# A change to a kernel

A Trainium2 kernel in raw Bass for eight cores. Each change is traced through the code before it is run; then its result is given, and at the end why.

## The inputs

From the reference program:

~~~python
kernel_name = 'mk_prb_d1_jaxref_2048_7d9f79'
def setup_inputs(seed: int = 0):
    np.random.seed(seed)
    _w = jnp.asarray
    def _L0_attn_setup():
        import jax, jax.numpy as jnp
        import numpy as np
        C = 8.0
        B, S, D = (4, 4096, 2048)
        key = jax.random.key(seed)
        k1, k2, k3, k4 = jax.random.split(key, 4)
        x = jax.random.normal(k1, (B, S, D), dtype=jnp.float32)
        std = 1.0 / np.sqrt(D)
        Wa = jax.random.normal(k2, (D, D), dtype=jnp.float32) * std
        Wx = jax.random.normal(k3, (D, D), dtype=jnp.float32) * std
        ba = jnp.zeros((D,), dtype=jnp.float32)
        bx = jnp.zeros((D,), dtype=jnp.float32)
        u = jax.random.uniform(k4, (D,), minval=0.9, maxval=0.999, dtype=jnp.float32)
        Lam = -jnp.log(u ** (-1.0 / C) - 1.0)
        return {'x': x, 'Wa': Wa, 'Wx': Wx, 'ba': ba, 'bx': bx, 'Lam': Lam}
    _L0_attn_in = _L0_attn_setup()
    def _L0_ffn_setup():
        import jax, jax.numpy as jnp
        import numpy as np
        RANK = 64
        SCALING = 1.0 / RANK
        TEMPERATURE = 1.0
        key = jax.random.key(seed)
        k_x, k_a, k_b, k_w = jax.random.split(key, 4)
        B_, S, D = (4, 2048, 2048)
        E, R, O = (8, RANK, 2048)
        x = jax.random.normal(k_x, (B_, S, D), dtype=jnp.float32)
        A = jax.random.normal(k_a, (E, R, D), dtype=jnp.float32) * (1.0 / np.sqrt(D))
        Bw = jax.random.normal(k_b, (E, O, R), dtype=jnp.float32) * 0.02
        Wr = jax.random.normal(k_w, (E, D), dtype=jnp.float32) * (1.0 / np.sqrt(D))
        br = jnp.zeros((E,), dtype=jnp.float32)
        return {'x': x, 'A': A, 'B': Bw, 'Wr': Wr, 'br': br}
    _L0_ffn_in = _L0_ffn_setup()
    _d = {
        "L0_attn_x": _L0_attn_in["x"],
        "L0_attn_Wa": _L0_attn_in["Wa"],
        "L0_attn_Wx": _L0_attn_in["Wx"],
        "L0_attn_ba": _L0_attn_in["ba"],
        "L0_attn_bx": _L0_attn_in["bx"],
        "L0_attn_Lam": _L0_attn_in["Lam"],
        "L0_ffn_A": _L0_ffn_in["A"],
        "L0_ffn_B": _L0_ffn_in["B"],
        "L0_ffn_Wr": _L0_ffn_in["Wr"],
        "L0_ffn_br": _L0_ffn_in["br"],
    }
    _x0 = _d["L0_attn_x"]
    _d["L0_attn_x"] = jax.random.normal(jax.random.fold_in(jax.random.key(seed), 1), (8, 2048, 2048), dtype=_x0.dtype)
    del _x0
    return _d
~~~

## The kernel

This version passes the check below. Parts that the changes do not touch are left out, as marked.

~~~python
import numpy as np
from contextlib import ExitStack
import concourse.bass as bass
import concourse.mybir as mybir
from concourse.bass_utils import run_bass_kernel_spmd
F32 = mybir.dt.float32
BF16 = mybir.dt.bfloat16
F16 = mybir.dt.float16
AF = mybir.ActivationFunctionType
ALU = mybir.AluOpType
AX = mybir.AxisListType.X
S = 2048
D = 2048
EPS = 1e-5
XS = 128.0
class Sem:
    def __init__(self, handle, name, marks, known):
        self.h = handle
        self.n = 0
        self.known = known
        self.at = marks.setdefault(name, {})
    def up(self, *key, by=1):
        self.n += by
        self.at[key] = self.n
        return self.h
    def __getitem__(self, key):
        key = key if isinstance(key, tuple) else (key,)
        return self, self.at[key] if self.known else self.at.get(key, 0)
class Eng:
    def __init__(self, e):
        self.e = e
        self.met = {}
    def wait_ge(self, *marks):
        for sem, v in marks:
            if self.met.get(id(sem), 0) < v:
                self.met[id(sem)] = v
                self.e.wait_ge(sem.h, v)
UNITS = 16
NR = 4
LA = 3
EU = (-2, -1)
XCOMBO = {"P1": 0, "P6": 1, "P7": 2, "P4": 3, "P2": 4, "P5": 5, "P3": 6}
SOURCE = {"P1": "A11", "P2": "A12", "P6": "S2", "P5": "S1", "P7": "S3",
          "P3": "S4", "P4": "A22"}
XD, WB, YB0 = 16, 6, 7
MADE = {"T1": (5, (("B12", 1), (0, -1))), "T3": (2, ((6, 1), ("B12", -1))),
        "T2": (1, ((2, 1), (0, 1))), "X3": (3, ((4, 1), (1, -1)))}
def items():
    out = [(0, u, n) for n in ("P1", "P2") for u in EU]
    for c in range(2):
        out += [(c, u, n) for n in ("P6", "P5", "P7", "P3", "P4") for u in EU]
        out += [(c, 0, "P1"), (c, 0, "P2")]
        for u in range(UNITS):
            y, last = u % 2 == 1, u == UNITS - 1
            out.append((c, u, "P6"))
            out += [(c, u, "H0")] if y else []
            out.append((c, u, "P5"))
            out += [(c, u, "H1")] if y else []
            out.append((c, u, "P7"))
            out += [(c, u, "H2")] if y else []
            out += [] if last else [(c, u + 1, "P1")]
            out += [(c, u, "H3")] if y else []
            out.append((c, u, "P3"))
            out += [(1, -2, "P1")] if last and c == 0 else []
            out.append((c, u, "P4"))
            if not last:
                out.append((c, u + 1, "P2"))
            elif c == 0:
                out += [(1, -2, "P2"), (1, -1, "P1"), (1, -1, "P2")]
    return out
ITEMS = items()
NP = len(ITEMS)
AT = {it: q for q, it in enumerate(ITEMS)}
# ... lines 74 to 92 left out
ROLE = roles()
GATED = [(0, 0), (0, 1), (1, 0), (1, 1), (0, 2), (0, 3), (1, 2), (1, 3)]
SPLITS = ((0, (0, 4)), (3, (6,)), (0, (5, 3)), (2, (2, 1)))
def extras():
    before, after = {}, {}
    def put(where, q, *step):
        where.setdefault(q, []).append(step)
    for c in range(2):
        put(before, AT[c, -1, "P7"], "router", c, 0)
        put(before, AT[c, -1, "P3"], "gates", c, 0)
        put(before, AT[c, -2, "P4"], "router", c, 1)
        q = AT[c, 0, "P1"]
        put(before, q, "gates", c, 1)
        for n in range(8):
            put(after, q + n - 1, "rows", c, n)
            put(before, q + n, "gated", c, n)
        for hp in range(8):
            put(after, AT[c, 2 * hp, "P6"], "bt load", c, hp)
    q = AT[0, 1, "P1"]
    for n in range(32):
        put(before, q + n * 6 // 7, "later load", n)
        put(after, q + n * 6 // 7 + 1, "later sum", n)
    put(after, q + 28, "roots")
    for hh, q in ((0, q + 29), (1, q + 79)):
        put(after, q, "diagonals", hh)
        put(before, q + 1, "spread", hh, 0)
        put(before, q + 2, "spread", hh, 1)
        put(before, q + 3, "land", 8 * hh)
        for kt in range(8):
            r, s = q + 5 + 6 * kt, 8 * hh + kt
            for k in range(4):
                put(after, r + k, "build", s, k)
            put(before, r + 2, "keep", s, 0)
            put(before, r + 2, "keep", s, 1)
            put(before, r + 4, "keep", s, 2)
            put(before, r + 4, "keep", s, 3)
            if kt < 7:
                put(before, r + 4, "land", s + 1)
    last = UNITS - 1
    for name, parts in (("P1", ((0, 0),)), ("P2", ((4, 0),)), ("P6", ((1, 0), (1, 1))),
                        ("P5", ((5, 0),)), ("H1", ((0, 1), (5, 1))), ("P7", ((2, 0), (2, 1))),
                        ("H2", ((4, 1),)), ("P3", ((6, 0), (6, 1))), ("P4", ((3, 0), (3, 1)))):
        for j, h in parts:
            put(after, AT[0, last, name] + 1, "reload", j, h)
    return before, after
def plan():
    steps = []
    add = steps.append
    before, after = extras()
    def item(q, combine=True, prep=True):
        if combine:
            add(("combine", q + LA + 1))
        steps.extend(before.get(q, ()))
        add(("product", q))
        if prep:
            add(("prep", q + LA))
        steps.extend(after.get(q, ()))
        add(("post", q))
    add(("constants",))
    for tb in range(2):
        for n in range(XD):
            add(("x load", tb, n))
    for name in ("A11", "A12"):
        for u in EU:
            add(("load", 0, u, name))
    for u in EU:
        for name in ("A21", "A22"):
            add(("load", 0, u, name))
    add(("mean", 0))
    for n in range(XD):
        add(("centre", 0, n))
    add(("scale", 0))
    add(("mean", 1))
    for kt in range(8):
        add(("norm", 0, kt))
    for n in range(XD):
        add(("centre", 1, n))
    add(("prep", 0))
    for kt in range(8, 16):
        add(("norm", 0, kt))
    add(("prep", 1))
    add(("scale", 1))
    add(("norm", 1, 0))
    add(("norm", 1, 8))
    item(0, False, False)
    add(("prep", 2))
    item(1, False, False)
    for kt in range(9):
        if kt < 7:
            add(("norm", 1, kt + 1))
            add(("norm", 1, kt + 9))
        for name, k in (("T1", kt), ("T2", kt - 1), ("T3", kt), ("X3", kt - 1)):
            if 0 <= k < 8:
                add(("made", name, k))
        if kt == 2:
            add(("prep", 3))
        if kt == 4:
            add(("combine", 4))
        if kt == 6:
            add(("combine", 5))
            add(("prep", 4))
    item(2, False)
    for q in range(3, NP):
        item(q)
    return steps
def program(marks, known):
    nc = bass.Bass("TRN2", target_bir_lowering=False)
    def din(name, shape, dt=F32):
        return nc.dram_tensor(name, shape, dt, kind="ExternalInput").ap()
    xin = din("x", [S, D])
    xT = din("xT", [D, S])
    wu = din("wu", [18, 4, 128, 1024])
# ... lines 205 to 213 left out
    out = nc.dram_tensor("out", [D, S], F32, kind="ExternalOutput").ap()
    hgd = nc.dram_tensor("hgd", [2, 4, 128, 2048], BF16, kind="Internal").ap()
    xd = nc.dram_tensor("xd", [7, 128, 8, 2, 512], F16, kind="Internal").ap()
    top = ExitStack()
    def sem(name):
        return Sem(top.enter_context(nc.semaphore(name)), name, marks, known)
    def sb(name, shape, dt=F32):
        return top.enter_context(nc.sbuf_tensor(name, shape, dt))
    ident = sb("identf", [128, 128])
    ones = sb("onesf", [128, 128])
# ... lines 224 to 249 left out
    ring = [sb(f"ring{j}", [128, 2048], BF16) for j in range(NR)]
# ... lines 251 to 255 left out
    bank = [top.enter_context(nc.psum_tensor(f"pb{j}", [128, 512], F32))
            for j in range(8)]
    cst_in = sem("cst_in")
# ... lines 259 to 261 left out
    x_in = [[sem(f"x_in{tb}_{n}") for n in range(16)] for tb in range(2)]
# ... lines 263 to 271 left out
    pe_stat, pe_made, pe_spread, pe_gate, pe_prod, pe_y = (
        sem(n) for n in ("pe_stat", "pe_made", "pe_spread", "pe_gate", "pe_prod", "pe_y"))
    act_x, act_g, act_w, act_r = (sem(n) for n in ("act_x", "act_g", "act_w", "act_r"))
    pool_x, pool_g, pool_w = (sem(n) for n in ("pool_x", "pool_g", "pool_w"))
    dve_s, dve_x, dve_g, dve_w, dve_r = (
        sem(n) for n in ("dve_s", "dve_x", "dve_g", "dve_w", "dve_r"))
    steps = plan()
    def ks(kt):
        return slice(kt * 128, kt * 128 + 128)
    def tcols(c, tb):
        return slice(c * 1024 + tb * 512, c * 1024 + tb * 512 + 512)
    def half(t, j):
        return t[:, j * 512:j * 512 + 512]
    def xc(j, kt, lo=False):
        o = kt * 1024 + (512 if lo else 0)
        return xs[j][:, o:o + 512]
    def x32(j, kt):
        return xs[j][:, kt * 1024:kt * 1024 + 1024].bitcast(F32)
    def source(tb, n):
        return ch[n][:] if tb else x32(1 if n < 8 else 3, n % 8)
    wb = [w[:] for w in wf] + [aux[:], btb[:].bitcast(F32)]
    auxh = [half(aux, o) for o in range(2)]
    T = [half(pa, i) for i in range(5)]
    BMT = T[0]
    DIAG = [[pa[:, 512 + 512 * w + 128 * i:640 + 512 * w + 128 * i] for i in range(4)]
            for w in range(2)]
    LT = [pa[:, 512 + 256 * i:768 + 256 * i] for i in range(4)]
    PAIR = [pa[:, 1536 + 512 * i:2048 + 512 * i].bitcast(F16).rearrange(
        "p (s w n) -> p s w n", s=2, w=2) for i in range(2)]
    sign16 = T[4].bitcast(BF16)
    SIGN = {1: sign16[:, 256:384], -1: sign16[:, 384:512]}
    MB, VB, TMPB = (4, 6), (5, 7), (4, 6, 5)
    RB, GB = (4, 5), (6, 7)
    C_, SCB, YB = 3, 2, (4, 5, 6, 7)
    S1B, S2B, XSB = ch[0], ch[1], ch[13]
    AB, IB, SB = [ch[j] for j in (2, 3, 4, 5)], [ch[j] for j in (6, 6, 7, 8)], ch[9:13]
    HT = {(0, 0): T[0], (1, 0): T[1], (0, 1): T[2], (1, 1): T[3], (2, 1): ch[6][:],
          (3, 1): ch[7][:], (2, 0): ch[8][:], (3, 0): ch[9][:]}
    LG, GX = (ch[10], ch[11]), (ch[12], ch[13])
    SG = [ch[14][:].bitcast(BF16), ch[15][:].bitcast(BF16)]
    def rt(c, hp, blk):
        j = blk if c or hp == 7 else blk % 2
        return (ch[14][:], ch[15][:], T[3], T[4])[j], rt_in[j]
    def rt_before(c, hp, blk):
        if hp == 0 and c == 0:
            return gating_done(0)
        if hp == 0:
            return gating_done(1)
        if c == 0 and hp == 7 and blk >= 2:
            return kept(15)
        return (dve_r["out", c, hp - 1, blk if c else 2 + blk % 2],)
    def wr_view(o):
        return bass.AP(wrhl, o, [[512, 128], [32, 16], [1, 8]])
    wr_src = bass.AP(pa, 4 * 512, [[2816, 128], [8, 16], [1, 8]])
    def tiles(first, step, n=2):
        return bass.AP(pa, 512 + 256 * first, [[2816, 128], [256 * step, n], [1, 256]])
    all_tiles = bass.AP(pa, 512, [[2816, 128], [512, 2], [256, 2], [1, 256]])
    all_means = bass.AP(pa, 0, [[2816, 128], [256, 2], [0, 2], [1, 256]])
    all_scales = bass.AP(bank[SCB], 0, [[512, 128], [256, 2], [0, 2], [1, 256]])
    def split_source(m):
        first, slots = SPLITS[m]
        return tiles(first, 1, len(slots))
    def split_into(m, w):
        return PAIR[m % 2][:, 0:len(SPLITS[m][1]), w, :]
    def kept(s):
        return [pair_out[m % 2][n][s, m] for m in (2, 3) for n in range(2)]
    def g4(t):
        return bass.AP(t, 0, [[32, 128], [8, 4], [1, 8]])
    def g4b(t):
        return bass.AP(t, 0, [[4, 128], [1, 4], [0, 8]])
    def g4s(t, o):
        return bass.AP(t, o, [[32, 128], [8, 4]])
    def hilo(q):
        r = ring[q % NR]
        return r[:, 0:1024], r[:, 1024:2048]
    def split_of(c, j, kt):
        if c:
            return (slot_in[j][kt // 4][j],)
        return act_x["hi", j, kt], (pool_x if j in (0, 4, 6, "B12") else dve_x)["lo", j, kt]
    def weight_of(q):
        return act_w["hi", q], pool_w["lo", q]
    def used(q):
        return (pe_y if ITEMS[q][2][0] == "H" else pe_prod)[q]
    def gating_done(c):
        return (act_g["hi", c, 7], pool_g["lo", c, 7], hg_out[0][c, 6], hg_out[1][c, 7],
                pe_gate["rows", c, 7], dve_g["gated", c, 7])
    def before(c, hp):
        return (c, hp - 1) if hp else (c - 1, 7)
    def weight_source(c, u, name):
        src = SOURCE[name]
        if src[0] == "A":
            again = u < 0 and src == "A22"
            return (wb_in[ROLE[c, u][src]]["again" if again else src, c, u],)
        return (dve_w[src, c, u],)
    NAME = {j: name for name, j in XCOMBO.items()}
    def sync_program(sync):
        q = Eng(sync)
        def load(c, u, name, key=None):
            r = ROLE[c, u][name]
            blk = ("A11", "A12", "A21", "A22").index(name)
            sync.dma_start(wb[r], wu[u + 2, blk]).then_inc(
                wb_in[r].up(key or name, c, u, by=16), 16)
        def residual(c, hp, blk):
            t, t_in = rt(c, hp, blk)
            sync.dma_start(t, xT[ks(hp + 8 * (blk // 2)), tcols(c, blk % 2)]).then_inc(
                t_in.up(c, hp, blk, by=16), 16)
        def store(c, hp, blk):
            q.wait_ge(dve_r["out", c, hp, blk])
            sync.dma_start(out[ks(hp + 8 * (blk // 2)), tcols(c, blk % 2)],
                           SB[blk][:]).then_inc(y_out[blk].up(c, hp, by=16), 16)
        def prep(i):
            if i >= NP:
                return
            c, u, name = ITEMS[i]
            n, s, last = u + 1, i % NR, u == UNITS - 1
            if name[0] == "H":
                kb = int(name[1])
                q.wait_ge(used(i - NR), *[hg_out[m % 2][c, m] for m in range(8)
                                          if GATED[m][1] == kb])
                sync.dma_start(ring[s][:], hgd[c, kb]).then_inc(hg_in[s].up(i, by=16), 16)
            elif u < 0:
                if name == "P5":
                    q.wait_ge(*weight_of(i))
                    load(c, u, "A22", "again")
                elif name == "P7":
                    q.wait_ge(*weight_of(i))
                    load(c, 0, "A21" if n == 0 else "A12")
                elif name == "P3" and n < 0:
                    q.wait_ge(*weight_of(i))
                    load(c, 0, "A22")
                elif name == "P3":
                    q.wait_ge(*weight_of(AT[c, -1, "P6"]), dve_w["S4", c, -1])
                    load(c, 0, "A11")
            elif last and c == 1:
# ... lines 406 to 409 left out
            elif name == "P5":
                q.wait_ge(*weight_of(i))
                load(1, -2, "A12") if last else load(c, n, "A11")
            elif name == "P7":
                q.wait_ge(dve_w["S3", c, u], dve_w["S2", c, u], *weight_of(AT[c, u, "P1"]))
                load(1, -1, "A11") if last else load(c, n, "A12")
                q.wait_ge(*weight_of(i))
                load(1, -1, "A12") if last else load(c, n, "A21")
            elif name == "P3":
                q.wait_ge(dve_w["S4", c, u], *weight_of(AT[c, u, "P6"]))
                load(1, -2, "A21") if last else load(c, n, "A22")
                if last:
                    q.wait_ge(*weight_of(i))
                    load(1, -2, "A22")
            elif name == "P4" and last:
                q.wait_ge(*weight_of(i))
                load(1, -1, "A21")
        def post(i):
            c, u, name = ITEMS[i]
            hp, last = u // 2, u == UNITS - 1
# ... lines 430 to 523 left out
    def tensor_program(tensor):
# ... lines 525 to 541 left out
        def y(i):
# ... lines 543 to 546 left out
            for o in range(2):
# ... lines 548 to 550 left out
                for tb in range(2):
# ... lines 552 to 562 left out
                    if kb == 3:
                        mm.then_inc(pe_y.up("y", c, hp, blk), 1)
            if kb == 3:
                pe_y.at[i,] = pe_y.n
            else:
                mm.then_inc(pe_y.up(i), 1)
        def bank_before(c, u, name):
            if name == "P6":
# ... lines 571 to 587 left out
            return dve_r["add", c, u - 1, "P3"] if name == "P2" else dve_r["add", c, u, "P2"]
        def product(i):
            c, u, name = ITEMS[i]
            if name[0] == "H":
# ... lines 592 to 599 left out
            j = XCOMBO[name]
            q.wait_ge(*weight_of(i))
            free = bank_before(c, u, name)
            if free:
                q.wait_ge(free)
            for kt in range(8):
                q.wait_ge(*split_of(c, j, kt))
                for n, (w, lo_x) in enumerate(((hi, False), (hi, True), (lo, False))):
                    mm = tensor.matmul(bank[b][:], w[:, ks(kt)], xc(j, kt, lo_x),
                                       start=(start and kt == 0 and n == 0),
                                       stop=(stop and kt == 7 and n == 2),
                                       skip_group_check=True)
            mm.then_inc(pe_prod.up(i), 1)
        made, earlier_made = 0, {}
        for step in steps:
            k, a = step[0], step[1:]
            if k == "mean":
                tb = a[0]
                q.wait_ge(cst_in["ones"])
                for n in range(XD):
                    q.wait_ge(x_in[tb][n]["x"])
                    mm = tensor.matmul(bank[MB[tb]][:], ones[:], source(tb, n), start=(n == 0),
                                       stop=(n == XD - 1), skip_group_check=True)
                mm.then_inc(pe_stat.up("mean", tb), 1)
            elif k == "centre":
                tb, n = a
                q.wait_ge(act_x["square", tb, n])
                tensor.matmul(bank[VB[tb]][:], ones[:], T[n % 4], start=(n == 0),
                              stop=(n == XD - 1), skip_group_check=True).then_inc(
                    pe_stat.up("square", tb, n), 1)
            elif k == "made":
                name, kt = a
                b = TMPB[made % 3]
                if made < 3:
                    q.wait_ge((dve_x["centred", 0, 15], dve_x["centred", 1, 15],
                               dve_x["norm", 0, 15])[made], dve_x["signs"])
                else:
                    q.wait_ge(*earlier_made[made % 3])
                j, terms = MADE[name]
                for n, (src, sign) in enumerate(terms):
                    q.wait_ge(*split_of(0, src, kt))
                    s = 1 if src == "B12" else src
                    for lo in (False, True):
                        mm = tensor.matmul(bank[b][:], SIGN[sign], xc(s, kt, lo),
                                           start=(n == 0 and not lo),
                                           stop=(n == len(terms) - 1 and lo),
                                           skip_group_check=True)
                mm.then_inc(pe_made.up(name, kt), 1)
                earlier_made[made % 3] = split_of(0, j, kt)
                made += 1
            elif k == "spread":
                hh, w = a
                q.wait_ge(dve_x["diagonals", hh], cst_in["ones"])
                if w:
                    q.wait_ge(act_x["spread", hh])
                else:
                    q.wait_ge(dve_x["n", 7] if hh else dve_r["add", 0, -2, "P3"])
                for i in range(4):
                    mm = tensor.matmul(bank[SCB][:, ks(i)], ones[:], DIAG[w][i],
                                       start=True, stop=True, skip_group_check=True)
                mm.then_inc(pe_spread.up(hh, w), 1)
            elif k == "router":
                router(*a)
            elif k == "gates":
# ... lines 664 to 667 left out
                for j in range(4):
                    mm = tensor.matmul(bank[GB[tb]][:, j * 8:j * 8 + 8], LG[tb][:, ks(j)],
                                       selr[:], start=True, stop=True, skip_group_check=True)
                mm.then_inc(pe_gate.up("logits", c, tb), 1)
            elif k == "gated":
                c, n = a
                q.wait_ge(dve_g["rows", c, n])
                q.wait_ge(dve_g["gated", c, n - 2] if n > 1 else dve_g["lt", c, n])
                for j in range(4):
                    mm = tensor.matmul(bank[GB[n % 2]][:, ks(j)], GX[n % 2][:, ks(j)], ident[:],
                                       start=True, stop=True, skip_group_check=True)
                mm.then_inc(pe_gate.up("rows", c, n), 1)
            elif k == "product":
                product(*a)
    def scalar_program(scalar):
        q = Eng(scalar)
        def split(j, kt, src):
            scalar.activation(xc(1 if j == "B12" else j, kt), src, AF.Copy).then_inc(
                act_x.up("hi", j, kt), 1)
        def sig(c, u, blk, src, bias, ht):
            dst = (IB if u % 2 else AB)[blk]
            scalar.activation(dst[:], src, AF.Sigmoid, bias=bias[:, ht:ht + 1],
                              scale=1.0 / XS).then_inc(act_r.up("sig", c, u, blk), 1)
        def copy(i):
            c, u, name = ITEMS[i]
            q.wait_ge(pe_prod[i])
            if u < 0:
# ... lines 695 to 702 left out
                elif name == "P4":
                    q.wait_ge(*split_of(0, 3, 7))
            else:
                dst, v, last = {"P1": (S1B, u - 1, "P7"), "P6": (S2B, u - 1, "P3"),
# ... lines 707 to 710 left out
                elif c:
                    q.wait_ge(dve_r["add", 0, 15, last])
            scalar.activation(dst, bank[u % 2][:], AF.Copy).then_inc(
                act_r.up("copy", c, u, name), 1)
        def post(i):
            c, u, name = ITEMS[i]
            if name in ("P1", "P6", "P7") or (u < 0 and name == "P4"):
# ... lines 718 to 749 left out
            if not isx and name in ("P5", "P3"):
# ... lines 751 to 754 left out
                else:
                    q.wait_ge(*weight_of(AT[c, -1, "P4"]))
                scalar.activation(btb[:, o * 1024:o * 1024 + 512], auxh[o], AF.Copy).then_inc(
                    act_w.up("bt", c, hp, o), 1)
            if name == "P4":
# ... lines 760 to 771 left out
        def pair(s, m):
            q.wait_ge(dve_x[("n", s) if m < 2 else ("X3", s)])
            if m > 1:
                q.wait_ge(*[pair_out[m % 2][n][s, m - 2] for n in range(len(SPLITS[m - 2][1]))])
            elif s:
                q.wait_ge(*[pair_out[m][n][s - 1, m + 2] for n in range(2)])
            scalar.activation(split_into(m, 0), split_source(m), AF.Copy).then_inc(
                act_x.up("pair", s, m), 1)
        made = 0
        for step in steps:
            k, a = step[0], step[1:]
            if k == "constants":
# ... lines 784 to 789 left out
                q.wait_ge(act_x["e"])
                scalar.activation(lam[:], cng[:], AF.Ln, bias=1.0).then_inc(act_x.up("ln"), 1)
                q.wait_ge(act_x["ln"])
                scalar.activation(cng[:], lam[:], AF.Copy, scale=-8.0).then_inc(
                    act_x.up("decay"), 1)
                q.wait_ge(wr_in["wr"], dve_x["router zero"])
                scalar.activation(wr_view(0), wr_src, AF.Copy).then_inc(act_x.up("router"), 1)
            elif k == "centre":
                tb, n = a
                q.wait_ge(dve_x["centred", tb, n])
                if n >= 4:
                    q.wait_ge(pe_stat["square", tb, n - 4])
                elif tb:
                    q.wait_ge(pe_stat["square", 0, 12 + n])
                scalar.activation(T[n % 4], source(tb, n), AF.Square).then_inc(
                    act_x.up("square", tb, n), 1)
            elif k == "scale":
                tb = a[0]
                q.wait_ge(pe_stat["square", tb, XD - 1], dve_x["eps"])
                scalar.activation(bank[VB[tb]][:], bank[VB[tb]][:], AF.Sqrt,
                                  bias=epsb[:, 1:2], scale=1.0 / XS ** 2).then_inc(
                    act_x.up("root", tb), 1)
            elif k == "norm":
                tb, n = a
                q.wait_ge(dve_x["norm", tb, n])
                kt = n % 8
                if tb == 1 and n < 8:
                    q.wait_ge(*split_of(0, 0, kt))
                split((0 if n < 8 else 4) if tb == 0 else ("B12" if n < 8 else 6), kt,
                      source(tb, n))
            elif k == "made":
                name, kt = a
                j = MADE[name][0]
                q.wait_ge(pe_made[name, kt])
                if name == "X3":
                    q.wait_ge(*split_of(0, 4, kt))
                split(j, kt, bank[TMPB[made % 3]][:])
                made += 1
            elif k == "roots":
# ... lines 829 to 833 left out
            elif k == "spread":
                hh, w = a
                if w == 0:
                    q.wait_ge(pe_spread[hh, 0])
                    if hh:
                        q.wait_ge(dve_x["n", 7])
                    scalar.activation(BMT, bank[SCB][:], AF.Copy).then_inc(
                        act_x.up("spread", hh), 1)
            elif k == "build":
# ... lines 843 to 849 left out
            elif k == "router":
# ... lines 851 to 854 left out
                else:
                    q.wait_ge(*split_of(0, 3, 7))
                scalar.activation(LG[tb][:], bank[RB[tb]][:], AF.Copy).then_inc(
                    act_g.up("logits", c, tb), 1)
            elif k == "gates":
# ... lines 860 to 890 left out
    def vector_program(vector):
        q = Eng(vector)
        def add(i):
            c, u, name = ITEMS[i]
            if u < 0:
                e = u + 2
                t = {"P2": T[e], "P7": ch[6 + e][:], "P3": T[2 + e]}[name]
                q.wait_ge(pe_prod[AT[c, u, "P5"] if name == "P7" else i],
                          act_r["copy", c, u, {"P2": "P1", "P7": "P7", "P3": "P6"}[name]])
                vector.tensor_tensor(t, t, bank[2 + e][:], ALU.add).then_inc(
                    dve_r.up("add", c, u, name), 1)
                return
            isx = u % 2
            s, b, blk = {"P2": (S1B, C_, 0), "P7": (S1B, C_, 3), "P3": (S2B, C_, 1)}[name]
            dst = (IB if isx else AB)[blk]
            hp = u // 2
            q.wait_ge(pe_prod[AT[c, u, "P5"] if name == "P7" else i],
                      act_r["copy", c, u, {"P2": "P1", "P7": "P7", "P3": "P6"}[name]])
            if isx and hp == 0:
                q.wait_ge(*gating_done(c))
            if isx and name == "P3":
                q.wait_ge(dve_r["scan", c, hp, 0])
            elif hp > 0 or c:
                q.wait_ge(dve_r["scan", *before(c, hp), 1 if isx and name == "P2" else blk])
            vector.tensor_tensor(dst[:], s[:], bank[b][:], ALU.add).then_inc(
                dve_r.up("add", c, u, name), 1)
# ... lines 917 to 961 left out
        def finish(c, hp, blk):
            sf = SB[blk]
            t, t_in = rt(c, hp, blk)
            q.wait_ge(pe_y["y", c, hp, blk], dve_r["scan", c, hp, blk | 1])
            if blk % 2 and c == 0:
                q.wait_ge(dve_r["carry", hp + 8 * (blk // 2)])
            vector.tensor_tensor(sf[:], sf[:], bank[YB[blk]][:], ALU.add).then_inc(
                dve_r.up("y", c, hp, blk), 1)
            q.wait_ge(dve_r["y", c, hp, blk], t_in[c, hp, blk])
            vector.tensor_tensor(sf[:], sf[:], t, ALU.add).then_inc(
                dve_r.up("out", c, hp, blk), 1)
        def post(i):
            c, u, name = ITEMS[i]
            hp, isx = u // 2, u % 2
# ... lines 976 to 1008 left out
        def combine(i):
            if i >= NP:
                return
            c, u, name = ITEMS[i]
            r = ROLE[c, u]
            a11, a12, a21, a22, s1, s2 = (
                wb[r[n]] for n in ("A11", "A12", "A21", "A22", "S1", "S2"))
            def s3():
                q.wait_ge(dve_w["S1", c, u], wb_in[r["A11"]]["A11", c, u])
                vector.tensor_tensor(a21, a11, a21, ALU.subtract).then_inc(
                    dve_w.up("S3", c, u), 1)
            if name == "P6":
                q.wait_ge(wb_in[r["A21"]]["A21", c, u], wb_in[r["A22"]]["A22", c, u])
                if u > 0:
                    q.wait_ge(*weight_of(AT[c, u - 1, "P3"]))
                elif u == 0:
                    q.wait_ge(*weight_of(AT[c, -1, "P3"]))
                vector.tensor_tensor(s1, a21, a22, ALU.add).then_inc(
                    dve_w.up("S1", c, u), 1)
                if u < 0:
                    s3()
                    q.wait_ge(dve_w["S3", c, u], *weight_of(AT[c, u, "P1"]))
                elif u > 0:
                    q.wait_ge(*weight_of(AT[c, u - 1, "P4"]))
                else:
                    q.wait_ge(*weight_of(AT[c, -2, "P4"]))
                q.wait_ge(dve_w["S1", c, u], wb_in[r["A11"]]["A11", c, u])
                vector.tensor_tensor(s2, s1, a11, ALU.subtract).then_inc(
                    dve_w.up("S2", c, u), 1)
            elif name == "P7" and u >= 0:
                s3()
            elif name == "P3":
                q.wait_ge(dve_w["S2", c, u], *weight_of(AT[c, u, "P2"]))
                vector.tensor_tensor(a12, a12, s2, ALU.subtract).then_inc(
                    dve_w.up("S4", c, u), 1)
        def build(s, kk):
            if kk == 0:
                hh = s // 8
                q.wait_ge(land_in[0]["land", s], land_in[1]["land", s], act_x["spread", hh])
                vector.tensor_tensor(all_tiles, all_tiles, all_means, ALU.subtract).then_inc(
                    dve_x.up("c", s), 1)
                q.wait_ge(dve_x["c", s], pe_spread[hh, 1])
                vector.tensor_tensor(all_tiles, all_tiles, all_scales, ALU.mult).then_inc(
                    dve_x.up("n", s), 1)
            elif kk == 2:
                q.wait_ge(dve_x["n", s], act_x["pair", s, 0], pool_x["pair", s, 0])
                vector.tensor_tensor(tiles(0, 2), tiles(2, 1), tiles(0, 2), ALU.subtract
                                     ).then_inc(dve_x.up("T1 T3", s), 1)
                q.wait_ge(dve_x["T1 T3", s], act_x["pair", s, 1], pool_x["pair", s, 1])
                vector.tensor_tensor(LT[3], LT[3], LT[0], ALU.subtract).then_inc(
                    dve_x.up("T2", s), 1)
                q.wait_ge(dve_x["T2", s])
                vector.tensor_tensor(LT[1], LT[1], LT[3], ALU.subtract).then_inc(
                    dve_x.up("X3", s), 1)
        def stats(tile, piece, src, *key):
            if piece == 0 and tile:
                q.wait_ge(dve_s["aggr", tile - 1])
            vector.bn_stats(st6[:, 6 * piece:6 * piece + 6], src).then_inc(dve_s.up(*key), 1)
            if piece == 3:
                q.wait_ge(dve_s[key])
                vector.bn_aggr(mv[:, 2 * tile:2 * tile + 2], st6[:]).then_inc(
                    dve_s.up("aggr", tile), 1)
        made = 0
        for step in steps:
            k, a = step[0], step[1:]
            if k == "constants":
# ... lines 1075 to 1077 left out
                q.wait_ge(id_in["ident"])
                vector.tensor_copy(SIGN[1], ident[:]).then_inc(dve_x.up("sign"), 1)
                vector.tensor_scalar(SIGN[-1], ident[:], -1.0, None, ALU.mult).then_inc(
                    dve_x.up("signs"), 1)
                q.wait_ge(wr_in["wr"], act_x["router"])
                vector.tensor_tensor(wr_view(8), wr_src, wr_view(0), ALU.subtract).then_inc(
                    dve_x.up("router"), 1)
            elif k == "centre":
                tb, n = a
                q.wait_ge(pe_stat["mean", tb])
                v = source(tb, n)
                vector.tensor_tensor(v, v, bank[MB[tb]][:], ALU.subtract).then_inc(
                    dve_x.up("centred", tb, n), 1)
            elif k == "scale":
                tb = a[0]
                q.wait_ge(act_x["root", tb])
                vector.reciprocal(bank[VB[tb]][:], bank[VB[tb]][:]).then_inc(
                    dve_x.up("scale", tb), 1)
            elif k == "norm":
                tb, n = a
                q.wait_ge(dve_x["scale", tb], act_x["square", tb, n])
                v = source(tb, n)
                vector.tensor_tensor(v, v, bank[VB[tb]][:], ALU.mult).then_inc(
                    dve_x.up("norm", tb, n), 1)
            elif k == "made":
                name, kt = a
                j = MADE[name][0]
                q.wait_ge(pe_made[name, kt], act_x["hi", j, kt])
                if name == "X3":
                    q.wait_ge(*split_of(0, 4, kt))
                vector.tensor_tensor(xc(j, kt, True), bank[TMPB[made % 3]][:], xc(j, kt),
                                     ALU.subtract).then_inc(dve_x.up("lo", j, kt), 1)
                made += 1
            elif k == "later sum":
# ... lines 1112 to 1114 left out
            elif k == "diagonals":
                hh = a[0]
                if hh:
                    q.wait_ge(*[done["pair", 7, m] for m in (2, 3) for done in (act_x, pool_x)])
                else:
                    q.wait_ge(act_x["sd", 1])
# ... lines 1121 to 1135 left out
            elif k == "rows":
# ... lines 1137 to 1144 left out
                else:
                    q.wait_ge(*split_of(0, 3, 7))
                vector.tensor_copy(GX[n % 2].rearrange("p (j e r) -> p j e r", j=4, e=2), gv
                                   ).then_inc(dve_g.up("rows", c, n), 1)
            elif k == "gated":
                c, n = a
                tb, kb = GATED[n]
                u, name = ((-2, "P2"), (-1, "P2"), (-2, "P3"), (-1, "P3"), (-2, "P4"), (-1, "P4"),
                           (-2, "P7"), (-1, "P7"))[n]
                q.wait_ge(act_r["copy", c, u, "P4"] if name == "P4" else dve_r["add", c, u, name])
                q.wait_ge(pe_gate["rows", c, n])
                vector.tensor_tensor(HT[kb, tb], HT[kb, tb], bank[GB[n % 2]][:], ALU.mult
# ... lines 1157 to 1161 left out
    def gates(vector, q, c, tb):
# ... lines 1163 to 1168 left out
        q.wait_ge(dve_g["mx", c, tb])
        vector.tensor_tensor(g4(g_ls), g4(g_lt), g4b(g_mx), ALU.subtract).then_inc(
            dve_g.up("ls", c, tb), 1)
        q.wait_ge(act_g["exp", c, tb])
# ... lines 1173 to 1195 left out
        q.wait_ge(dve_g["c", c, tb])
        vector.scalar_tensor_tensor(g_g[tb][:], g_pr[:], 1.0 / (64.0 * XS), g_c1[:], ALU.mult,
                                    ALU.mult).then_inc(dve_g.up("gates", c, tb), 1)
    def pool_program(pool):
        q = Eng(pool)
        def less(dst, src, hi, mark, *key_of):
            pool.tensor_tensor(dst, src, hi, ALU.subtract).then_inc(mark.up(*key_of), 1)
        for step in steps:
            k, a = step[0], step[1:]
            if k == "norm":
                tb, n = a
                kt = n % 8
                j = (0 if n < 8 else 4) if tb == 0 else ("B12" if n < 8 else 6)
                s = 1 if j == "B12" else j
                q.wait_ge(dve_x["norm", tb, n], act_x["hi", j, kt])
                less(xc(s, kt, True), source(tb, n), xc(s, kt), pool_x, "lo", j, kt)
            elif k == "build":
                s, kk = a
                for m in {1: (0, 1), 3: (2, 3)}.get(kk, ()):
                    q.wait_ge(act_x["pair", s, m])
                    less(split_into(m, 1), split_source(m), split_into(m, 0), pool_x,
                         "pair", s, m)
            elif k == "gated":
                c, n = a
                tb, kb = GATED[n]
                sg = SG[n % 2]
                q.wait_ge(act_g["hi", c, n])
                if n >= 2:
                    q.wait_ge(hg_out[n % 2][c, n - 2])
                less(half(sg, 1), HT[kb, tb], half(sg, 0), pool_g, "lo", c, n)
            elif k == "prep":
# ... lines 1227 to 1230 left out
                hi, lo = hilo(i)
                q.wait_ge(*weight_source(c, u, name), act_w["hi", i])
                if i >= NR:
                    q.wait_ge(used(i - NR))
# ... lines 1235 to 1244 left out
    with nc.Block("all") as blk:
        @blk.sync
        def _(sync):
            sync_program(sync)
        @blk.tensor
        def _(tensor):
            tensor_program(tensor)
        @blk.scalar
        def _(scalar):
            scalar_program(scalar)
        @blk.vector
        def _(vector):
            vector_program(vector)
        @blk.gpsimd
        def _(gpsimd):
            pool_program(gpsimd)
    top.close()
    return nc
def build_nc():
    marks = {}
    program(marks, False)
    return program(marks, True)
def _prep_shared(inputs):
# ... lines 1268 to 1270 left out
    A = np.asarray(inputs["L0_ffn_A"], f32)
    B = np.asarray(inputs["L0_ffn_B"], f32)
# ... lines 1273 to 1277 left out
    def tiles(W):
        v = W.reshape(2, -1, 128, 2, 8, 128)
        return v.transpose(1, 0, 3, 5, 4, 2).reshape(-1, 4, 128, 1024)
# ... lines 1281 to 1287 left out
    return {
# ... lines 1289 to 1295 left out
        "brb": np.ascontiguousarray(np.tile(br.reshape(1, 8), (128, 4))),
# ... lines 1297 to 1300 left out
def kernel(**inputs):
    x = np.asarray(inputs["L0_attn_x"], np.float32)
    shared = _prep_shared(inputs)
    nc = build_nc()
    in_maps = [dict(shared, x=np.ascontiguousarray(x[c]),
                    xT=np.ascontiguousarray(x[c].T)) for c in range(8)]
    res = run_bass_kernel_spmd(nc, in_maps, core_ids=list(range(8)))
    outp = np.empty((8, S, D), np.float32)
    for c, r in enumerate(res.results):
        outp[c] = np.asarray(r["out"]).T
    return outp
~~~

## The check

Each version is built for the chip and then run in the instruction-level simulator with its race detector on. The run must end, and the outputs must be finite and agree with the reference within bounds. A version can fail by a data race, a semaphore race, a deadlock, NaN or inf, wrong values, a read of memory that it has not written, or a refusal by the build. The simulator fills memory that was never written with NaN and refuses most reads of bytes that still belong to an earlier tile.

## Change 1, to the kernel above

~~~diff
--- before.py
+++ after.py
@@ -43,12 +43,12 @@
 SOURCE = {"P1": "A11", "P2": "A12", "P6": "S2", "P5": "S1", "P7": "S3",
           "P3": "S4", "P4": "A22"}
 XD, WB, YB0 = 16, 6, 7
-MADE = {"T1": (5, (("B12", 1), (0, -1))), "T3": (2, ((6, 1), ("B12", -1))),
-        "T2": (1, ((2, 1), (0, 1))), "X3": (3, ((4, 1), (1, -1)))}
+EORD = (("P5", "P6", "P7", "P3", "P4"), ("P6", "P5", "P7", "P3", "P4"))
+MADE = {"T3": (2, 1, 0), "X3": (3, 4, 1)}
 def items():
     out = [(0, u, n) for n in ("P1", "P2") for u in EU]
     for c in range(2):
-        out += [(c, u, n) for n in ("P6", "P5", "P7", "P3", "P4") for u in EU]
+        out += [(c, u, n) for n in EORD[c] for u in EU]
         out += [(c, 0, "P1"), (c, 0, "P2")]
         for u in range(UNITS):
             y, last = u % 2 == 1, u == UNITS - 1
@@ -139,13 +139,11 @@
     steps = []
     add = steps.append
     before, after = extras()
-    def item(q, combine=True, prep=True):
-        if combine:
-            add(("combine", q + LA + 1))
+    def item(q):
+        add(("combine", q + LA + 1))
         steps.extend(before.get(q, ()))
         add(("product", q))
-        if prep:
-            add(("prep", q + LA))
+        add(("prep", q + LA))
         steps.extend(after.get(q, ()))
         add(("post", q))
     add(("constants",))
@@ -158,41 +156,67 @@
     for u in EU:
         for name in ("A21", "A22"):
             add(("load", 0, u, name))
-    add(("mean", 0))
+    for n in range(XD):
+        add(("mean", 0, n))
+    add(("mean out", 0))
     for n in range(XD):
         add(("centre", 0, n))
+        add(("mean", 1, n))
+    add(("mean out", 1))
     add(("scale", 0))
-    add(("mean", 1))
+    add(("prep", 0))
     for kt in range(8):
         add(("norm", 0, kt))
+        add(("split", 0, kt))
     for n in range(XD):
         add(("centre", 1, n))
-    add(("prep", 0))
-    for kt in range(8, 16):
-        add(("norm", 0, kt))
+    add(("product", 0))
     add(("prep", 1))
+    add(("product", 1))
+    for kt in range(8):
+        add(("norm", 0, kt + 8))
+        add(("split", 4, kt))
     add(("scale", 1))
-    add(("norm", 1, 0))
-    add(("norm", 1, 8))
-    item(0, False, False)
     add(("prep", 2))
-    item(1, False, False)
-    for kt in range(9):
-        if kt < 7:
-            add(("norm", 1, kt + 1))
-            add(("norm", 1, kt + 9))
-        for name, k in (("T1", kt), ("T2", kt - 1), ("T3", kt), ("X3", kt - 1)):
-            if 0 <= k < 8:
-                add(("made", name, k))
-        if kt == 2:
+    add(("product", 2))
+    for kt in range(8):
+        add(("norm", 1, kt))
+        add(("T1", kt))
+        add(("split", 5, kt))
+        if kt == 3:
+            add(("combine", 4))
             add(("prep", 3))
-        if kt == 4:
-            add(("combine", 4))
-        if kt == 6:
+            add(("post", 0))
+        if kt == 5:
             add(("combine", 5))
             add(("prep", 4))
-    item(2, False)
-    for q in range(3, NP):
+            add(("post", 1))
+    add(("product", 3))
+    add(("post", 2))
+    add(("product", 4))
+    for kt in range(8):
+        add(("norm", 1, kt + 8))
+        add(("T2", kt))
+        add(("split", 1, kt))
+        if kt == 2:
+            add(("prep", 5))
+            add(("post", 3))
+        if kt == 4:
+            add(("combine", 6))
+            add(("prep", 6))
+    add(("product", 5))
+    add(("post", 4))
+    add(("combine", 7))
+    for kt in range(8):
+        add(("made", "T3", kt))
+        add(("made", "X3", kt))
+        add(("split", 6, kt))
+        if kt == 1:
+            add(("prep", 7))
+        if kt == 4:
+            add(("prep", 8))
+    add(("post", 5))
+    for q in range(6, NP):
         item(q)
     return steps
 def program(marks, known):
@@ -301,6 +325,7 @@
     sign16 = T[4].bitcast(BF16)
     SIGN = {1: sign16[:, 256:384], -1: sign16[:, 384:512]}
     MB, VB, TMPB = (4, 6), (5, 7), (4, 6, 5)
+    MEAN = [half(ring[3][:].bitcast(F32), tb) for tb in range(2)]
     RB, GB = (4, 5), (6, 7)
     C_, SCB, YB = 3, 2, (4, 5, 6, 7)
     S1B, S2B, XSB = ch[0], ch[1], ch[13]
@@ -347,7 +372,14 @@
     def split_of(c, j, kt):
         if c:
             return (slot_in[j][kt // 4][j],)
-        return act_x["hi", j, kt], (pool_x if j in (0, 4, 6, "B12") else dve_x)["lo", j, kt]
+        return act_x["hi", j, kt], (dve_x if j in (2, 3) else pool_x)["lo", j, kt]
+    def centred(tb, n):
+        return (pool_x if n % 3 == 2 else dve_x)["centred", tb, n]
+    def split_tile(j, kt):
+        return {0: (source(0, kt), dve_x["norm", 0, kt]),
+                4: (source(0, kt + 8), dve_x["norm", 0, kt + 8]),
+                6: (source(1, kt + 8), dve_x["norm", 1, kt + 8]),
+                5: (source(1, kt), dve_x["T1", kt]), 1: (source(1, kt), dve_x["T2", kt])}[j]
     def weight_of(q):
         return act_w["hi", q], pool_w["lo", q]
     def used(q):
@@ -391,7 +423,7 @@
                 sync.dma_start(ring[s][:], hgd[c, kb]).then_inc(hg_in[s].up(i, by=16), 16)
             elif u < 0:
                 if name == "P5":
-                    q.wait_ge(*weight_of(i))
+                    q.wait_ge(*weight_of(i), dve_w["S2", c, u])
                     load(c, u, "A22", "again")
                 elif name == "P7":
                     q.wait_ge(*weight_of(i))
@@ -614,13 +646,12 @@
         for step in steps:
             k, a = step[0], step[1:]
             if k == "mean":
-                tb = a[0]
-                q.wait_ge(cst_in["ones"])
-                for n in range(XD):
-                    q.wait_ge(x_in[tb][n]["x"])
-                    mm = tensor.matmul(bank[MB[tb]][:], ones[:], source(tb, n), start=(n == 0),
-                                       stop=(n == XD - 1), skip_group_check=True)
-                mm.then_inc(pe_stat.up("mean", tb), 1)
+                tb, n = a
+                q.wait_ge(cst_in["ones"], x_in[tb][n]["x"])
+                mm = tensor.matmul(bank[MB[tb]][:], ones[:], source(tb, n), start=(n == 0),
+                                   stop=(n == XD - 1), skip_group_check=True)
+                if n == XD - 1:
+                    mm.then_inc(pe_stat.up("mean", tb), 1)
             elif k == "centre":
                 tb, n = a
                 q.wait_ge(act_x["square", tb, n])
@@ -631,19 +662,16 @@
                 name, kt = a
                 b = TMPB[made % 3]
                 if made < 3:
-                    q.wait_ge((dve_x["centred", 0, 15], dve_x["centred", 1, 15],
-                               dve_x["norm", 0, 15])[made], dve_x["signs"])
+                    q.wait_ge(dve_x["norm", 1, 15], dve_x["signs"])
                 else:
                     q.wait_ge(*earlier_made[made % 3])
-                j, terms = MADE[name]
-                for n, (src, sign) in enumerate(terms):
+                j, plus, minus = MADE[name]
+                for src, sign in ((plus, 1), (minus, -1)):
                     q.wait_ge(*split_of(0, src, kt))
-                    s = 1 if src == "B12" else src
                     for lo in (False, True):
-                        mm = tensor.matmul(bank[b][:], SIGN[sign], xc(s, kt, lo),
-                                           start=(n == 0 and not lo),
-                                           stop=(n == len(terms) - 1 and lo),
-                                           skip_group_check=True)
+                        mm = tensor.matmul(bank[b][:], SIGN[sign], xc(src, kt, lo),
+                                           start=(sign == 1 and not lo),
+                                           stop=(sign == -1 and lo), skip_group_check=True)
                 mm.then_inc(pe_made.up(name, kt), 1)
                 earlier_made[made % 3] = split_of(0, j, kt)
                 made += 1
@@ -682,7 +710,7 @@
     def scalar_program(scalar):
         q = Eng(scalar)
         def split(j, kt, src):
-            scalar.activation(xc(1 if j == "B12" else j, kt), src, AF.Copy).then_inc(
+            scalar.activation(xc(j, kt), src, AF.Copy).then_inc(
                 act_x.up("hi", j, kt), 1)
         def sig(c, u, blk, src, bias, ht):
             dst = (IB if u % 2 else AB)[blk]
@@ -796,7 +824,7 @@
                 scalar.activation(wr_view(0), wr_src, AF.Copy).then_inc(act_x.up("router"), 1)
             elif k == "centre":
                 tb, n = a
-                q.wait_ge(dve_x["centred", tb, n])
+                q.wait_ge(centred(tb, n))
                 if n >= 4:
                     q.wait_ge(pe_stat["square", tb, n - 4])
                 elif tb:
@@ -809,14 +837,18 @@
                 scalar.activation(bank[VB[tb]][:], bank[VB[tb]][:], AF.Sqrt,
                                   bias=epsb[:, 1:2], scale=1.0 / XS ** 2).then_inc(
                     act_x.up("root", tb), 1)
-            elif k == "norm":
-                tb, n = a
-                q.wait_ge(dve_x["norm", tb, n])
-                kt = n % 8
-                if tb == 1 and n < 8:
+            elif k == "mean out":
+                tb = a[0]
+                q.wait_ge(pe_stat["mean", tb])
+                scalar.activation(MEAN[tb], bank[MB[tb]][:], AF.Copy).then_inc(
+                    act_x.up("mean", tb), 1)
+            elif k == "split":
+                j, kt = a
+                src, mark = split_tile(j, kt)
+                q.wait_ge(mark)
+                if j == 1:
                     q.wait_ge(*split_of(0, 0, kt))
-                split((0 if n < 8 else 4) if tb == 0 else ("B12" if n < 8 else 6), kt,
-                      source(tb, n))
+                split(j, kt, src)
             elif k == "made":
                 name, kt = a
                 j = MADE[name][0]
@@ -1017,7 +1049,7 @@
                 q.wait_ge(dve_w["S1", c, u], wb_in[r["A11"]]["A11", c, u])
                 vector.tensor_tensor(a21, a11, a21, ALU.subtract).then_inc(
                     dve_w.up("S3", c, u), 1)
-            if name == "P6":
+            if name == (EORD[c][0] if u < 0 else "P6"):
                 q.wait_ge(wb_in[r["A21"]]["A21", c, u], wb_in[r["A22"]]["A22", c, u])
                 if u > 0:
                     q.wait_ge(*weight_of(AT[c, u - 1, "P3"]))
@@ -1025,6 +1057,7 @@
                     q.wait_ge(*weight_of(AT[c, -1, "P3"]))
                 vector.tensor_tensor(s1, a21, a22, ALU.add).then_inc(
                     dve_w.up("S1", c, u), 1)
+            if name == "P6":
                 if u < 0:
                     s3()
                     q.wait_ge(dve_w["S3", c, u], *weight_of(AT[c, u, "P1"]))
@@ -1084,10 +1117,11 @@
                     dve_x.up("router"), 1)
             elif k == "centre":
                 tb, n = a
-                q.wait_ge(pe_stat["mean", tb])
-                v = source(tb, n)
-                vector.tensor_tensor(v, v, bank[MB[tb]][:], ALU.subtract).then_inc(
-                    dve_x.up("centred", tb, n), 1)
+                if n % 3 != 2:
+                    q.wait_ge(pe_stat["mean", tb])
+                    v = source(tb, n)
+                    vector.tensor_tensor(v, v, bank[MB[tb]][:], ALU.subtract).then_inc(
+                        dve_x.up("centred", tb, n), 1)
             elif k == "scale":
                 tb = a[0]
                 q.wait_ge(act_x["root", tb])
@@ -1099,6 +1133,16 @@
                 v = source(tb, n)
                 vector.tensor_tensor(v, v, bank[VB[tb]][:], ALU.mult).then_inc(
                     dve_x.up("norm", tb, n), 1)
+            elif k == "T1":
+                kt = a[0]
+                q.wait_ge(dve_x["norm", 1, kt], dve_x["norm", 0, kt])
+                vector.tensor_tensor(source(1, kt), source(1, kt), source(0, kt), ALU.subtract
+                                     ).then_inc(dve_x.up("T1", kt), 1)
+            elif k == "T2":
+                kt = a[0]
+                q.wait_ge(dve_x["norm", 1, kt + 8], *split_of(0, 5, kt))
+                vector.tensor_tensor(source(1, kt), source(1, kt + 8), source(1, kt), ALU.subtract
+                                     ).then_inc(dve_x.up("T2", kt), 1)
             elif k == "made":
                 name, kt = a
                 j = MADE[name][0]
@@ -1202,13 +1246,18 @@
             pool.tensor_tensor(dst, src, hi, ALU.subtract).then_inc(mark.up(*key_of), 1)
         for step in steps:
             k, a = step[0], step[1:]
-            if k == "norm":
-                tb, n = a
-                kt = n % 8
-                j = (0 if n < 8 else 4) if tb == 0 else ("B12" if n < 8 else 6)
-                s = 1 if j == "B12" else j
-                q.wait_ge(dve_x["norm", tb, n], act_x["hi", j, kt])
-                less(xc(s, kt, True), source(tb, n), xc(s, kt), pool_x, "lo", j, kt)
+            if k == "mean out":
+                tb = a[0]
+                q.wait_ge(act_x["mean", tb])
+                for n in range(2, XD, 3):
+                    v = source(tb, n)
+                    less(v, v, MEAN[tb], pool_x, "centred", tb, n)
+            elif k == "split":
+                j, kt = a
+                q.wait_ge(act_x["hi", j, kt])
+                if j == 1:
+                    q.wait_ge(*split_of(0, 0, kt))
+                less(xc(j, kt, True), split_tile(j, kt)[0], xc(j, kt), pool_x, "lo", j, kt)
             elif k == "build":
                 s, kk = a
                 for m in {1: (0, 1), 3: (2, 3)}.get(kk, ()):
~~~

### Trace

1. The diff in its order.
- `EORD` makes chunk 0 edge items run P5, P6, P7, P3, P4. `MADE` keeps only T3 and X3.
- `items()` uses `EORD[c]`. `item()` loses its flags.
- `plan()` is rewritten up to item 6, with new steps "mean out", "split", "T1", "T2".
- `MEAN` is a float32 view of `ring[3]`.
- `split_of` moves slots 1 and 5 to `pool_x`. `centred` and `split_tile` are new.
- sync `prep` for P5 also waits `dve_w["S2", c, u]`.
- tensor: mean is one matmul per step; "made" uses new operands and first waits.
- scalar: "mean out" and "split" are added, "norm" removed.
- vector: `combine` makes S1 at P5 for chunk 0; centring skips `n % 3 == 2`; T1 and T2 are SBUF subtractions.
- pool: a third of the centring, and the lo splits.

2. Algebra. Old T1 is B12 - X0, old T3 is X6 - B12, old T2 is T3 + X0, old X3 is X4 - T2. New T1 is `source(1, kt) - source(0, kt)`, the same. New T2 is `source(1, kt + 8)` minus T1, which is B22 - B12 + B11, equal to the old one. `"T3": (2, 1, 0)` is T2 - X0 = B22 - B12. `"X3": (3, 4, 1)` is unchanged. Values agree up to rounding.

3. `MEAN`. `ring[3]` holds 2048 bf16, 4096 bytes, so 1024 float32 and two halves of 512. Scalar writes each half at "mean out" before pool reads it under `q.wait_ge(act_x["mean", tb])`. GpSimd never touches PSUM here. The next writer is prep 3: hi covers MEAN[0], lo covers MEAN[1]. Could pool still be reading? Scalar reaches prep 3 after squares of tb 1, each behind `q.wait_ge(centred(tb, n))`; n = 14 is pool's last centring. Pool's lo write waits for `act_w["hi", i]`. Ordered.

4. Centring by two engines. Pool takes n = 2, 5, 8, 11, 14; vector takes 0, 1, 3, ..., 15. The matmul reads of the source end before `pe_stat["mean", tb]`, which "mean out" awaits. Norm waits `act_x["square", tb, n]`, behind the right `centred` mark, so n = 2, 8 and 14 are covered. On `pool_x` marks 1 to 10 are centrings and the lo marks follow.

5. PSUM in the statistics. Matmul squares go to bank 5 while mean 1 accumulates in bank 6: different banks. For tb 0, scalar "mean out" reads bank 4 after `pe_stat["mean", 0]`, and vector "centre" 0, 0 reads bank 4 after the same mark. Nothing orders these two reads. The Trainium skill's PSUM page says a ScalarE read and a VectorE read of one bank and quadrant at once raise a collision on the chip. Neither writes, so in the sense of a data race the bytes cannot change; whether the simulator counts two reads as a bank conflict is not shown. This stays a risk. For tb 1, scalar issues "mean out" 1 before `act_x["root", 0]`, which vector's scale 0 awaits before centre 1, so that pair is ordered.

6. Splits, kt = 0, 3, 7. Split 0 reads `xs[1]` as float32 and writes `xs[0]`; split 4 reads `xs[3]` and writes `xs[4]`. T1 rewrites `ch[kt]` after norms (1, kt) and (0, kt). Split 5 reads it. T2 waits `*split_of(0, 5, kt)`, both hi and lo, so the overwrite follows both readers. Split 1 overwrites `xs[1]` at kt, where B11 lay: its readers are split 0, awaited by `*split_of(0, 0, kt)`, and T1, earlier on vector than the awaited T2 mark. X3 overwrites `xs[3]` behind `split_of(0, 4, kt)` on both engines.

7. "made". There are 16 trips on banks 4, 6, 5. The first three wait `dve_x["norm", 1, 15]`: vector reads of banks 4, 6 and 5 precede that mark, and scalar's reads lie behind root 1. Later trips wait both readers of three trips earlier. Signs and lo order give start once and stop once.

8. Items and banks. New items: 0, 1 P1; 2, 3 P2; 4, 5 P5; 6, 7 P6; 8, 9 P7; 10, 11 P3; 12, 13 P4. Product 4 overwrites a bank that P2 filled; the printed end of `bank_before` gives `dve_r["add", c, u, "P2"]`, which vector makes in post 2, a step before product 4. Post 2 needs the copy of post 0, which needs product 0: no cycle. Add P7 still waits `pe_prod` of P5.

9. Weights. Combine runs for 4, 5, 6, 7, then `item(6)` does 10; 8 and 9 are edge P7 and do nothing. S1 now exists before P5, and S2 comes at P6. Could "again" A22 overwrite a buffer that S2 still reads, given that `roles` is left out? The sync line now waits `dve_w["S2", c, u]`, which covers the case that S1 shares A22's buffer. Sync then stalls at prep 5 until combine 7. Vector reaches combine 7 with x and weight loads already issued, through T2, post 3 and post 4, none of which shows a need for a later sync load. Prep 6, 7 and 8 need products 2, 3 and 4, all earlier in the tensor order. No deadlock in the printed lines.

10. Reuse of `ch`. T3 no longer depends on slot 6, so `split_of(0, 3, 7)` no longer implies pool finished reading `ch[8..15]`. Does scalar's `LG[0]` write to `ch[10]` race with pool's lo (6, 2)? Router (0, 0) comes before product 9, after product 8 waited `pool_w["lo", 8]`. Pool does prep 8 after split 6 at kt = 4, so `ch[10]` and `ch[11]` are released. `GX` in `ch[12]`, `ch[13]` and `SG` come after products 10 and 11, which wait slot 6 for every kt. `ch[6]`, `ch[7]` follow P6's waits on slot 1. Closed by these chains.

11. Router bank. Made trip 15, X3 at kt 7, now ends in bank 4, and router (0, 0) targets `RB[0]` = 4. Products 6 to 8 wait slots 1 and 2, not slot 3's vector read. The router's own waits are left out, so this cannot be decided; it is no finding.

12. Weighing. The printed dependencies close for data, weights, rings and edge banks, and the added S2 wait meets the one hazard of the reorder. Riskiest new access: scalar's bank 4 read beside vector's, two reads with no write between them. Second: the router's bank 4, on unseen lines. `MEAN`'s reuse of `ring[3]` closes at `q.wait_ge(centred(tb, n))`. The forecast is a pass, with a bank conflict as the main alternative.

Verdict before the run: it passes the check (chance of passing: 64 in 100).

### Result

The version failed with a data race.

~~~text
PsumBankConflict: PSUM bank conflict (core 0): DVE READ(pb4) and the earlier Activation READ(pb4) both use PSUM bank 4, partitions 0-31, and nothing orders them: the earlier instruction is Activation instruction #12 and engine DVE is only synchronized with Activation instructions through #11.
Prior Instruction I-9430 : ACT Activation out=[dt.float32@ring3_set:[[1024, 128], [1, 512]]] in=[dt.float32@pb4_set:[[512, 128], [1, 512]], 0, 1, 0] func=ActivationFunctionType.Copy  update:S[act_x]++1
Current Instruction I-11531 : DVE TensorTensor out=[dt.float32@xs1_set:[[4096, 128], [1, 512]]] in=[dt.float32@xs1_set:[[4096, 128], [1, 512]], dt.float32@pb4_set:[[512, 128], [1, 512]]] op=AluOpType.subtract  update:S[dve_x]++1
~~~

## Trying a fix

Step 5 found this pair. Activation instruction #12 is "mean out" 0, copying `pb4` into `MEAN[0]` (`ring3`); DVE, synchronized only through #11, subtracts the same bank. Centring must wait for `act_x["mean", tb]`. Step 11's bank 4 reuse needs `split_of(0, 3, 7)` before the router.

~~~diff
--- before.py
+++ after.py
@@ -688,4 +688,5 @@
                 mm.then_inc(pe_spread.up(hh, w), 1)
             elif k == "router":
+                q.wait_ge(*split_of(0, 3, 7))
                 router(*a)
             elif k == "gates":
@@ -1119,5 +1120,5 @@
                 tb, n = a
                 if n % 3 != 2:
-                    q.wait_ge(pe_stat["mean", tb])
+                    q.wait_ge(pe_stat["mean", tb], act_x["mean", tb])
                     v = source(tb, n)
                     vector.tensor_tensor(v, v, bank[MB[tb]][:], ALU.subtract).then_inc(
~~~

Scalar's copy needs only the mean matmuls, so the vector wait orders the two readers of banks 4 and 6 and closes no cycle. The router wait covers both readers of the last X3 trip, which end before post 5, while the router comes later; it repeats a wait harmlessly if left-out lines hold it. The main risk is another hidden fault of the reorder, in lines that are left out, such as edge banks or weight roles. Chance of passing: 72 in 100.

The patched version deadlocked.

~~~text
DeadlockException: Deadlock detected!
simulate(): machine quiescent with 5 timeline(s) still parked — deadlock:
  Core 0: PE waits for ACT, ACT waits for DVE, DVE waits for PE.
  Core 0: PE is stuck at I-1499 (EventSemaphore, just before kernel.py:640): act_w (Sem192) is 5 and must be >= 6. ACT I-9599 (Activation, kernel.py:920) would add 1, but comes 13 instructions after I-9586, where ACT is stuck; 278 more instructions would add to it.
  Core 0: ACT is stuck at I-9586 (EventSemaphore, just before kernel.py:714): dve_x (Sem198) is 78 and must be >= 107. DVE I-11668 (TensorTensor, kernel.py:1153) would add 1, but comes 2 instructions after I-11666, where DVE is stuck; 112 more instructions would add to it.
[cut]
~~~

### A second try, on top of the first

The bank conflict is gone from the output, which is cut; a fault it hid now shows. PE lacks the sixth `act_w` mark, so it stands at product 5. ACT stands before it in `split`, asking `dve_x` for 107. DVE is at 78, held at the first "made" step by `pe_made`, which PE gives after product 5. All norms, T1 and T2 are issued before that, so no split should ask for more than 78. The change counts its subtraction under `dve_x.up("T2", kt)`, while `build` already uses `dve_x.up("T2", s)`. For 0 to 7 these are one key. The first pass leaves `build`'s later count in `marks`, and scalar, written before vector in the second pass, reads that one. The new mark needs its own key where set and where read. "T1" differs from "T1 T3".

~~~diff
--- before.py
+++ after.py
@@ -380,5 +380,5 @@
                 4: (source(0, kt + 8), dve_x["norm", 0, kt + 8]),
                 6: (source(1, kt + 8), dve_x["norm", 1, kt + 8]),
-                5: (source(1, kt), dve_x["T1", kt]), 1: (source(1, kt), dve_x["T2", kt])}[j]
+                5: (source(1, kt), dve_x["T1", kt]), 1: (source(1, kt), dve_x["T2 tile", kt])}[j]
     def weight_of(q):
         return act_w["hi", q], pool_w["lo", q]
@@ -1144,5 +1144,5 @@
                 q.wait_ge(dve_x["norm", 1, kt + 8], *split_of(0, 5, kt))
                 vector.tensor_tensor(source(1, kt), source(1, kt + 8), source(1, kt), ALU.subtract
-                                     ).then_inc(dve_x.up("T2", kt), 1)
+                                     ).then_inc(dve_x.up("T2 tile", kt), 1)
             elif k == "made":
                 name, kt = a
~~~

Split 1 then waits for its own subtraction, at most 78, which DVE has passed, so ACT reaches prep 5, PE reaches product 5 and the first T3 trip follows. Counts do not change, only the name of a mark. The first run stopped early and the second before any T3 trip, so the router, gates and most edge banks of the new order are untested; left-out waits there are the main risk. The other new keys match no printed one. Chance of passing: 77 in 100.

The patched version passed the check.

The check confirms both cures in the simulator; the patched version was not run on a chip. The new vector wait adds an order only for half 0. For half 1 the copy of bank 6 was already ordered before centring through `act_x["root", 0]` and vector's "scale" 0, as step 5 says. `pe_stat["mean", tb]` beside the new wait is redundant. The first try's "needs `split_of(0, 3, 7)` before the router" was a guess: `router`'s own waits are left out, and no run tested that hunk alone. If they already hold it, it adds nothing.

## Why change 1 failed

Two rules decide the case. Two engines may not use one PSUM bank and quadrant together, two reads included, as the Trainium skill's PSUM page states. Before the change VectorE alone read the means out of banks 4 and 6; the change gave ScalarE a second read of them. On a chip the page measured wrong data for colliding ScalarE and VectorE reads; a shared release makes an overlap likely.

The second rule lies in the code: `self.at[key] = self.n` keeps one count per key and semaphore, and `marks` carries the first tracing's last value into the second. A reader traced before the marking engine therefore gets the last count under that key, not the nearest one. Before the change only `build` used ("T2", s) on `dve_x`, so nothing overwrote it. A wait for a count that depends on the waiter's own later work is a deadlock on a chip as well.

The trace in hindsight. Step 5 found the exact pair and wrote "Nothing orders these two reads", then excused it with "Neither writes, so in the sense of a data race the bytes cannot change". The PSUM page it cited says colliding readers mostly get wrong data. Steps 5 and 12 should have made this the finding.

Step 9's "No deadlock in the printed lines" is false as well, as the run after the first try showed. Step 6 trusted "the awaited T2 mark" without looking for a second writer of that key, and step 12's "The printed dependencies close for data" falls with it. Step 11 was right to leave the router's bank undecided, since the waits in `router` are left out.

To carry over. When a change gives a second engine a read of a PSUM bank, check that a wait, or a chain of waits, orders it against every other engine's access to that bank and quadrant, reads included. When it adds a mark to a table filled by an earlier tracing, look for the same key elsewhere on that semaphore.
